# A change to a kernel

A Trainium2 kernel in raw Bass. Each change is traced through the code before it is run; then its result is given, and at the end why.

## The inputs

From the reference program:

~~~python
kernel_name = 'mk_conv_preact_d4_conv_nhwc96_e064d3'
~~~

The reference program's inputs, by name, type and shape:

~~~text
x: float32 [8, 64, 64, 96]
L0_conv_in_proj_w: float32 [384, 96]
L0_conv_conv_w: float32 [192, 1, 3, 3]
L0_conv_conv_b: float32 [192]
L0_conv_x_proj_w: float32 [4, 48, 192]
L0_conv_dt_proj_w: float32 [4, 192, 16]
L0_conv_dt_proj_b: float32 [4, 192]
L0_conv_A_logs: float32 [768, 16]
L0_conv_Ds: float32 [768]
L0_conv_ln_gamma: float32 [192]
L0_conv_ln_beta: float32 [192]
L0_conv_out_proj_w: float32 [96, 192]
L1_conv_in_proj_w: float32 [384, 96]
L1_conv_conv_w: float32 [192, 1, 3, 3]
L1_conv_conv_b: float32 [192]
L1_conv_x_proj_weight: float32 [4, 38, 192]
L1_conv_dt_projs_weight: float32 [4, 192, 6]
L1_conv_dt_projs_bias: float32 [4, 192]
L1_conv_A_logs: float32 [768, 16]
L1_conv_Ds: float32 [768]
L1_conv_out_norm_w: float32 [192]
L1_conv_out_norm_b: float32 [192]
L1_conv_out_proj_w: float32 [96, 192]
L2_conv_in_proj_w: float32 [384, 96]
L2_conv_conv_w: float32 [192, 1, 3, 3]
L2_conv_conv_b: float32 [192]
L2_conv_x_proj_w: float32 [4, 38, 192]
L2_conv_dt_projs_w: float32 [4, 192, 6]
L2_conv_dt_projs_b: float32 [4, 192]
L2_conv_A_logs: float32 [4, 192, 16]
L2_conv_Ds: float32 [4, 192]
L2_conv_ln_g: float32 [192]
L2_conv_ln_b: float32 [192]
L2_conv_out_proj_w: float32 [96, 192]
L3_conv_W_in: float32 [384, 96]
L3_conv_conv_w: float32 [192, 3]
L3_conv_conv_b: float32 [192]
L3_conv_W_x: float32 [38, 192]
L3_conv_W_dt: float32 [192, 6]
L3_conv_b_dt: float32 [192]
L3_conv_A_log: float32 [192, 16]
L3_conv_D: float32 [192]
L3_conv_W_out: float32 [96, 192]
~~~

## The kernel

This version passes the check below. Parts that the changes do not touch are left out, as marked.

~~~python
from contextlib import ExitStack
import numpy as np
import concourse.bass as bass
from concourse import mybir
F32 = mybir.dt.float32
BF16 = mybir.dt.bfloat16
ALU = mybir.AluOpType
ACT = mybir.ActivationFunctionType
P = 128
NBATCH, SIDE, DM = 8, 64, 96
L = SIDE * SIDE
DI = 2 * DM
NS = 16
RMAX = 16
PAIRS = NBATCH // 2
TILES = 3
BANK = 512
BANKS_L = L // BANK
ROWS_PER_BANK = BANK // SIDE
CH = 1024
HALVES = CH // BANK
NCH = L // CH
PAD = SIDE + 2
GN_EPS = LN_EPS = 1e-5
KINDS = ["cross", "snake", "cross", "causal"]
DIRS = {"cross": 4, "snake": 4, "causal": 1}
SEQS = {"cross": 2, "snake": 2, "causal": 1}
STEPS = TILES * NS
QUADS, GROUP = 4, 32
UNITS = STEPS // 2
TILE_UNITS = UNITS // TILES
PAIRS_OF_GROUPS = UNITS // QUADS
# ... lines 33 to 51 stand in the diff
        return [(slice(0, SIDE), natural[:, a:b, :])]
    lo, hi = SIDE - 1 - a, SIDE - 1 - b
    flipped = natural[:, lo:(hi if hi >= 0 else None):-1, 1::2]
    return [(slice(0, None, 2), natural[:, a:b, 0::2]), (slice(1, None, 2), flipped)]
def column_order(kind, image):
    if kind != "snake":
        return [(slice(0, SIDE), image.rearrange("p h w -> p w h"))]
    return [(slice(0, None, 2), image[:, 0::2, :].rearrange("p h w -> p w h")),
            (slice(1, None, 2), image[:, 1::2, ::-1].rearrange("p h w -> p w h"))]
def both_orders(kind, image, col):
    if kind != "snake":
        return [(col[:, :, :], image.rearrange("p h w -> p w h"))]
    E, O, down, odd = slice(0, None, 2), slice(1, None, 2), slice(SIDE - 1, None, -2), slice(SIDE - 2, None, -2)
    parts = [(E, E, E, E), (O, E, down, O), (O, O, O, odd), (E, O, odd, down)]
    return [(col[:, cw, ch], image[:, h, w].rearrange("p h w -> p w h")) for cw, ch, h, w in parts]
def stage_semaphores(nc, ctx, names):
    return {n: ctx.enter_context(nc.semaphore(n)) for n in names.split()}
# ... lines 69 to 72 left out
def to_channels_stage(nc, T, x_in, x_t):
    names = ("tokens_in0 tokens_in1 transposed copied tokens_used stored0 stored1")
    blocks = L // P
    BANKS = 4
    with ExitStack() as ctx:
        sem = stage_semaphores(nc, ctx, names)
        tokens = [ctx.enter_context(nc.sbuf_tensor(f"tokens{j}", [P, blocks, DM], F32)) for j in range(2)]
        chan = [ctx.enter_context(nc.sbuf_tensor(f"chan{j}", [DM, L], F32)) for j in range(2)]
        ps = ctx.enter_context(nc.psum_tensor("ps_t", [P, BANKS, BANK], F32))
        tokens_in, stored = [sem["tokens_in0"], sem["tokens_in1"]], [sem["stored0"], sem["stored1"]]
        with nc.Block() as block:
# ... lines 84 to 99 left out
            def _(pe):
                for b in range(NBATCH):
                    pe.wait_ge(tokens_in[b % 2], 16 * (b // 2 + 1))
                    for c in range(BANKS_L):
# ... lines 104 to 106 left out
                        for j in range(4):
                            mm = pe.transpose(ps[0:DM, n % BANKS, j * P:(j + 1) * P], tokens[b % 2][:, 4 * c + j, :],
                                              T["ident"][:, :])
                            if j == 3:
                                mm.then_inc(sem["transposed"], 1)
                    pe.wait_ge(sem["transposed"], (b + 1) * BANKS_L)
                    pe.sem_inc(sem["tokens_used"], 1)
# ... lines 114 to 124 left out
def setup_stage(nc, T, W, layers, neg_a):
    names = ("logs_in exp_done neg_done stored")
    with ExitStack() as ctx:
        sem = stage_semaphores(nc, ctx, names)
        cols = [DIRS[KINDS[n]] * TILES * NS for n in layers]
# ... lines 130 to 151 left out
def expand_stage(nc, kind, T, W, x_t, useq, zgate):
    K = SEQS[kind]
    causal = kind == "causal"
    TAPS = 3 if causal else 9
    PE_TAPS = 0 if causal else 2
# ... lines 157 to 165 left out
    with ExitStack() as ctx:
        sem = stage_semaphores(nc, ctx, names)
        def sb(name, shape, dt=F32):
            return ctx.enter_context(nc.sbuf_tensor(name + W["tag"], shape, dt))
# ... lines 170 to 180 left out
        ps = ctx.enter_context(nc.psum_tensor("ps_e" + W["tag"], [P, 3, BANK], F32))
        psg = ctx.enter_context(nc.psum_tensor("ps_g" + W["tag"], [P, BANK], F32))
        pst = ctx.enter_context(nc.psum_tensor("ps_t" + W["tag"], [P, 2, 2, BANK], F32))
# ... lines 184 to 202 left out
        with nc.Block() as block:
# ... lines 204 to 234 left out
            def _(pe):
# ... lines 236 to 243 left out
                def project(s, which, m, blocks=range(BANKS_L)):
# ... lines 245 to 248 left out
                    for c in blocks:
                        cols = slice(c * BANK, (c + 1) * BANK)
# ... lines 251 to 254 left out
                        bank = ps[:, (m + c) % 3, :]
                        if t != 1:
                            mm = pe.matmul(bank, win[:, o:o + P], xn[half][:, t // 2, cols], start=True, stop=True)
                        else:
                            for b in range(2):
                                mm = pe.matmul(bank[64 * b:64 * b + 64, :], win[:, o + P:o + DI],
                                               xn[half][:, b, cols], start=True, stop=True)
                        mm.then_inc(sem["ps_full"], 1)
                def add_taps(s, j):
# ... lines 264 to 270 left out
                    for a in range(2):
                        r = PIECE_ROWS * j + ROWS_PER_BANK * a
                        for n in range(PE_TAPS):
                            mm = pe.matmul(pst[:, j % 2, a, :], diag[:, t * PE_TAPS + n, :],
# ... lines 275 to 309 left out
            def _(act):
# ... lines 311 to 313 left out
                def normalise(p, half):
                    act.wait_ge(sem["scale_ready"], p + 1)
                    for b in range(2):
                        act.activation(xn[half][:, b, :], xn[half][:, b, :], ACT.Identity, bias=nbias[:, b:b + 1],
                                       scale=rstd[:, b:b + 1]).then_inc(sem["normed"], 1)
# ... lines 319 to 333 left out
                def take_gate(s, m):
                    n = turns.index(("gate", s))
                    slot_free(n)
                    dst = image(ready[n % 2])
# ... lines 338 to 399 left out
            def _(dve):
# ... lines 401 to 422 left out
                def invert(p):
# ... lines 424 to 426 left out
                    dve.scalar_tensor_tensor(out=nbias[:], in0=gmean[:], scalar=-1.0, in1=rstd[:], op0=ALU.mult,
                                             op1=ALU.mult).then_inc(sem["scale_ready"], 1)
                def weight(t, tap):
                    return convw[:, t * TAPS + tap:t * TAPS + tap + 1]
                def begin(s, j):
# ... lines 432 to 447 left out
                    dve.scalar_tensor_tensor(out=image(acc[s % TILES])[:, a:b, :], in0=tap_view(t, PE_TAPS, a, b),
                                             scalar=weight(t, PE_TAPS),
                                             in1=pst[:, j % 2].rearrange("p a (h w) -> p (a h) w", w=SIDE),
                                             op0=ALU.mult, op1=ALU.add).then_inc(sem["started"], 1)
# ... lines 452 to 493 left out
def scan_stage(nc, kind, T, W, useq, neg_a, yseq, bcdram, splitdram):
    K = DIRS[kind]
    both_ways = K > 1
    G = SEQS[kind] * PAIRS
    NC = K * PAIRS * NCH
    BODY_CHUNKS = 2
    BS = BODY_CHUNKS * STEPS
    BODY_TILES = BODY_CHUNKS * TILES
    H_START = 4
    BU = BODY_CHUNKS * UNITS
    BODY_PAIRS = BODY_CHUNKS * PAIRS_OF_GROUPS
    on_pool = [v for v in range(BU) if v % TILE_UNITS in POOL_UNITS]
    PB = len(on_pool)
# ... lines 507 to 514 stand in the diff
        return v // QUADS
    def batch_of(v):
        return v // BATCH_UNITS % 2
    def c_count(v):
        return 64 * (v // BATCH_UNITS + 1)
    def b_count(k):
        return 64 * (k // B_RING + 1)
    def delta_count(j):
        return 128 * (j // DELTA_RING + 1)
    def du_count(j):
        return 128 * (j // DU_RING + 1)
    C_BODY = 64 * 2 * BODY_CHUNKS
    B_BODY = 64 * PB // B_RING
    DELTA_BODY = 128 * BODY_PAIRS // DELTA_RING
    DU_BODY = 128 * BODY_PAIRS // DU_RING
# ... lines 530 to 535 left out
    with ExitStack() as ctx:
        sem = stage_semaphores(nc, ctx, names)
        def sb(name, shape, dt=F32):
            return ctx.enter_context(nc.sbuf_tensor(name + W["tag"], shape, dt))
        def ring(name, n, shape=(P, CH), dt=F32):
            return [sb(f"{name}{j}", list(shape), dt) for j in range(n)]
        pick = sb("pick", [96, 2 * QUADS, P], BF16)
        dd = ring("dd", 2, (P, TILES, P))
        u, wx, wdt = ring("u", 2, (P, TILES, CH)), ring("wx", 2, (P, TILES, 96)), ring("wdt", 2, (32, TILES, P))
        bdt, na, bc = ring("bdt", 2, (P, TILES)), ring("na", 2, (P, TILES * NS)), ring("bc", 2, (96, CH), BF16)
        flat = sb("flat", [P, FLAT])
        split = sb("split", [P, 3, FLAT], BF16)
        rows = sb("rows", [64, CH])
        dts = ring("dts", 2, (32, CH))
        relu, ex, log, excess = (sb(name, [P, CH]) for name in ("relu", "ex", "log", "excess"))
        delta, du, ybuf = sb("delta", [P, CH + 1]), sb("du", [P, CH]), sb("ybuf", [P, CH])
        delta4, du4 = ring("delta4_", DELTA_RING, (P, 2, CH)), ring("du4_", DU_RING, (P, 2, CH + 1))
        decay = ring("decay", DECAY_RING)
        h = ring("h", H_RING, (P, 2, CH + 1))
        c4, b4 = ring("c4_", QUADS), ring("b4_", B_RING)
        made = ring("made", MADE_RING, (P, 2, CH))
        c_in = [sem[f"c_in{j}"] for j in range(QUADS)]
        b_in = [sem[f"b_in{j}"] for j in range(B_RING)]
# ... lines 559 to 566 stand in the diff
        def backward(q):
            return both_ways and q % 2 == 1
        def chunk_and_direction(i, q):
            if not both_ways:
                return i * BODY_CHUNKS + q, (i * BODY_CHUNKS + q) // (PAIRS * NCH)
            if not backward(q):
                return i, i // (PAIRS * NCH)
            return (i // NCH) * NCH + ((i % NCH) * -1 + (NCH - 1)), i // (PAIRS * NCH) + SEQS[kind]
        with nc.Block() as block:
            @block.sync
            def _(sp):
                def load(i, q):
                    C, k = chunk_and_direction(i, q)
                    sp.dma_start(dd[q][:], W["dd"][k]).then_inc(sem["x_full"], 16)
                    sp.dma_start(u[q][:], useq[C].rearrange("t q l -> q t l")).then_inc(sem["x_full"], 16)
                    sp.dma_start(wx[q][:], W["wx"][k]).then_inc(sem["x_full"], 16)
                    sp.dma_start(wdt[q][:], W["wdt"][k]).then_inc(sem["x_full"], 16)
                    sp.dma_start(bdt[q][:], W["bdt"][k]).then_inc(sem["x_full"], 16)
                def load_decay(i, q):
                    sp.dma_start(na[q][:], neg_a[chunk_and_direction(i, q)[1]]).then_inc(sem["na_in"], 16)
                def store_rows(C, q):
                    sp.wait_ge(sem["rows_saved"], C * HALVES + HALVES)
                    sp.dma_start(bcdram[q], rows[:]).then_inc(sem["rows_stored"], 16)
# ... lines 590 to 593 left out
                def store_split(C):
                    sp.wait_ge(sem["split_lo"], C + 1)
                    sp.dma_start(splitdram.rearrange("c (p f) -> p c f", f=FLAT), split[:])\
                        .then_inc(sem["split_stored"], 16)
                def load_bc(C, q):
                    sp.wait_ge(sem["split_stored"], C * 16 + 16)
                    sp.dma_start(bc[q][:], splitdram.rearrange("c (r l) -> (c r) l", l=CH)).then_inc(sem["bc_in"], 16)
                def load_quad(dst, signal, v, base):
                    q = v // UNITS % BODY_CHUNKS
                    for j in range(QUADS):
                        row = base + NS * batch_of(v) + QUADS * (v % QUADS) + j
                        sp.dma_start(dst[GROUP * j:GROUP * j + GROUP, :],
                                     bcdram[q, row:row + 1, :].broadcast_to((GROUP, CH))).then_inc(signal, 16)
                def load_c(v):
                    load_quad(c4[v % QUADS], c_in[v % QUADS], v, 2 * NS)
                def load_b(k):
                    load_quad(b4[k % B_RING], b_in[k % B_RING], on_pool[k % PB] + BU * (k // PB), 0)
                def spread_pair(dst, signal, src, j, at=0):
                    first = 2 * GROUP * (j % 2)
                    for c in range(2):
                        for r in range(QUADS):
                            sp.dma_start(dst[GROUP * r:GROUP * r + GROUP, c, at:at + CH],
                                         src[first + GROUP * c:first + GROUP * c + GROUP, :])\
                                .then_inc(signal, 16)
                def spread_delta(j):
                    spread_pair(delta4[j % DELTA_RING], delta_in[j % DELTA_RING], delta[:, 1:], j)
                def spread_du(j):
                    spread_pair(du4[j % DU_RING], du_in[j % DU_RING], du, j, 1)
                def store_y(i, C0, T_):
                    q, t = T_ // TILES, T_ % TILES
                    sp.wait_ge(sem["y_copied"], C0 * TILES + (T_ + 2))
# ... lines 625 to 631 stand in the diff
                    if v >= BU:
                        return
                    n, T_ = v % TILE_UNITS, v // TILE_UNITS
# ... lines 635 to 644 stand in the diff
                    if n == DU_OUT_AT[1]:
                        spread_du(2 * T_ + 3)
                    if n == DELTA_OUT_AT[0]:
                        sp.wait_ge(sem["delta_ready"], C0 * TILES + (T_ + 2))
                        spread_delta(2 * T_ + 2)
                    if n == DELTA_OUT_AT[1]:
                        spread_delta(2 * T_ + 3)
                def chunk_work(i, C0, v):
                    q, n = v // UNITS, v % UNITS
                    Q = (q + 1) % BODY_CHUNKS
                    I = i if q + 1 < BODY_CHUNKS else (i + 1) % (NC // BODY_CHUNKS)
                    if n == LOAD_AT:
                        sp.wait_ge(sem["reduced"], C0 * UNITS + (q * UNITS + H_RING + REDUCE_LAG - (TILE_UNITS - 1 - SKIP_AT)))
# ... lines 658 to 669 left out
                sp.dma_start(pick[:], W["pick"].bitcast(BF16)).then_inc(sem["pick_in"], 16)
                store_rows(0, 0)
                load_flat(0, 0)
                sp.wait_ge(sem["delta_ready"], 1)
# ... lines 674 to 677 left out
                sp.wait_ge(sem["du_ready"], 1)
                for j in range(2):
                    spread_du(j)
                for k in range(B_RING):
                    load_b(k)
                store_split(0)
                load_bc(0, 0)
                for v in range(Y_STORE + 1):
                    after_gate(0, 0, v)
                with sp.Fori(0, NC // BODY_CHUNKS) as i:
                    C0 = i * BODY_CHUNKS
                    for v in range(Y_STORE + 1, BU + Y_STORE + 1):
# ... lines 690 to 696 stand in the diff
                    sp.wait_ge(sem[name], 16 * (NC + 1))
                bodies = NC // BODY_CHUNKS
                for g in range(QUADS):
                    sp.wait_ge(c_in[g], bodies * C_BODY + c_count(g))
                for k in range(B_RING):
                    sp.wait_ge(b_in[k], bodies * B_BODY + b_count(k))
                for j in range(2):
                    sp.wait_ge(delta_in[j], bodies * DELTA_BODY + delta_count(j))
                    sp.wait_ge(du_in[j], bodies * DU_BODY + du_count(j))
# ... lines 706 to 724 stand in the diff
                    if a == 0 and s == 0:
                        pe.wait_ge(sem["x_full"], C * 80 + 80)
                    mm = pe.matmul(psc[0:96, HALF[a]], wx[q][:, s, :], u[q][:, s, HALF[a]],
                                   start=(s == 0), stop=(s == TILES - 1))
                    if s == TILES - 1:
                        mm.then_inc(sem["proj_full"], 1)
                def project_delta(seen, q, t, a):
                    pe.wait_ge(sem["dts_ready"], seen * HALVES + (a + 1))
                    pe.wait_ge(sem["rows_saved"], seen * HALVES + (a + 1))
                    pe.matmul(psc[:, HALF[a]], wdt[q][:, t, :], dts[q][:, HALF[a]], start=True, stop=True)\
# ... lines 735 to 752 stand in the diff
                def remainder(C):
                    pe.wait_ge(sem["flat_in"], C * 16 + 16)
                    pe.wait_ge(sem["split_hi"], C + 1)
                    pe.matmul(psc[:, 0:FLAT], T["ident"][:, :], flat[:], start=True, stop=False, skip_group_check=True)
                    pe.matmul(psc[:, 0:FLAT], T["less_bf"][:, :], split[:, 0, :], start=False, stop=False,
                              skip_group_check=True).then_inc(sem["rest_ready"], 1)
                def less_mid(C):
                    pe.wait_ge(sem["split_mid"], C + 1)
                    pe.matmul(psc[:, 0:FLAT], T["less_bf"][:, :], split[:, 1, :], start=False, stop=True,
                              skip_group_check=True).then_inc(sem["lo_ready"], 1)
                def reduce(C0, v):
                    pe.wait_ge(sem["gated"], C0 * UNITS + (v + 1 + REDUCE_LAG))
                    if v % TILE_UNITS == 0:
                        pe.wait_ge(sem["y_copied"], C0 * TILES + (v // TILE_UNITS + 1))
# ... lines 767 to 780 stand in the diff
                pe.wait_ge(sem["zeroed"], H_RING)
                for cols in HALF:
                    mm = pe.matmul(psy[:, cols], T["ident"][:, :], h[0][:, 0, cols], start=True, stop=True)
                mm.then_inc(sem["reduced"], H_RING)
                for a in range(HALVES):
                    for s in range(TILES):
                        project_x(0, 0, a, s)
                for a in range(HALVES):
                    project_delta(0, 0, 0, a)
                for term in range(4):
                    for a in range(HALVES):
                        add_up(0, term, a)
                psc_free(0)
# ... lines 794 to 814 stand in the diff
                        for j, at in enumerate(XDBL_AT):
                            if (t, n) == at:
                                if j == 0:
                                    psc_free(C0 * TILES + after)
                                project_x(C0 + (q + 1), (q + 1) % BODY_CHUNKS, j // TILES, j % TILES)
                        if (t, n) == REST_AT:
                            psc_free(C0 * TILES + after)
                            remainder(C0 + (q + 1))
                        if (t, n) == LESS_MID_AT:
                            less_mid(C0 + (q + 1))
                        if s % 2 == 1:
                            reduce(C0, s // 2 - REDUCE_LAG)
                for v in range(REDUCE_LAG):
# ... lines 828 to 842 stand in the diff
                    dve.wait_ge(sem["decay_ready"], S + (s + 1))
                    v = s // 2
                    if s % 2 == 0:
                        dve.wait_ge(sem["reduced"], C0 * UNITS + (v + 1 + REDUCE_LAG))
                        dve.wait_ge(sem["state_saved"], C0 * UNITS + (v + 1))
                    if s == 0:
                        dve.wait_ge(sem["state_zeroed"], g + 1)
                    k = s % STEPS
                    order = slice(None, None, -1) if backward(q) else slice(None)
                    first = state[:, q if both_ways else 0, k:k + 1]
                    out = h[v % H_RING][:, s % 2, 1:]
                    if v in on_pool:
                        p = on_pool.index(v)
                        dve.wait_ge(sem["pool_multiplied"], body * PB + (p + 1))
                        dve.tensor_tensor_scan(out, slot[s % 2][:, order], made[p % MADE_RING][:, s % 2, order],
                                               first, ALU.mult, ALU.add).then_inc(sem["h_ready"], 1)
                    else:
                        dve.wait_ge(sem["b_multiplied"], body * by_vector(BS - 1) + by_vector(s))
                        dve.tensor_tensor_scan(out, decay[s % DECAY_RING][:, order], slot[s % 2][:, order],
                                               first, ALU.mult, ALU.add).then_inc(sem["h_ready"], 1)
                dve.sem_inc(sem["h_ready"], H_START)
# ... lines 864 to 876 stand in the diff
            def _(act):
                def decay_of(i, s):
                    i, s = i + s // BS, s % BS
                    q, t, n = place(s)
                    C = i * BODY_CHUNKS
                    S = C * STEPS + s
                    j = pair_of(s // 2)
                    if s % (2 * QUADS) == 0:
                        act.wait_ge(delta_in[j % DELTA_RING], i * DELTA_BODY + delta_count(j))
                    if t == 0 and n == 0:
                        act.wait_ge(sem["na_in"], C * 16 + 16 * (q + 1))
                    k = s % STEPS
                    if s // 2 in on_pool:
                        act.wait_ge(sem["h_ready"], S + (H_START - 1))
# ... lines 891 to 898 stand in the diff
                    act.wait_ge(sem["h_ready"], C0 * STEPS + (2 * v + 2 + H_START))
                    q = v // UNITS
                    act.copy(state[:, q if both_ways else 0, k:k + 2], h[v % H_RING][:, :, CH])\
                        .then_inc(sem["state_saved"], 1)
                def copy_projected(C, q, a, count):
                    act.wait_ge(sem["proj_full"], count)
                    act.wait_ge(sem["rows_stored"], C * 16)
                    act.copy(rows[:, HALF[a]], psc[0:64, HALF[a]]).then_inc(sem["rows_saved"], 1)
                    act.copy(dts[q][:, HALF[a]], psc[64:96, HALF[a]]).then_inc(sem["dts_ready"], 1)
                def parts(A, q, t, count):
                    act.wait_ge(sem["proj_full"], count)
                    bias = bdt[q][:, t:t + 1]
                    act.activation(relu[:], psc[:], ACT.Relu, bias=bias).then_inc(sem["relu_ready"], 1)
                    act.activation(ex[:], psc[:], ACT.Abs, bias=bias).then_inc(sem["abs_ready"], 1)
                def exponential(A):
                    act.wait_ge(sem["abs_ready"], A + 1)
                    act.activation(ex[:], ex[:], ACT.Exp, scale=-1.0).then_inc(sem["exp_ready"], 1)
                    act.wait_ge(sem["exp_ready"], A + 1)
                    act.activation(excess[:], ex[:], ACT.Identity, bias=1.0)\
                        .then_inc(sem["one_plus_ready"], 1)
                def logarithm(A):
                    act.wait_ge(sem["exp_ready"], A + 1)
                    act.activation(log[:], ex[:], ACT.Ln, bias=1.0).then_inc(sem["log_ready"], 1)
                def correction(A):
                    act.wait_ge(sem["one_plus_ready"], A + 1)
                    act.activation(excess[:], excess[:], ACT.Identity, bias=1.0, scale=-1.0)\
                        .then_inc(sem["excess_ready"], 1)
# ... lines 926 to 932 stand in the diff
                def first_part(C):
                    act.wait_ge(sem["flat_in"], C * 16 + 16)
                    act.wait_ge(sem["split_stored"], C * 16)
                    act.copy(split[:, 0, :], flat[:]).then_inc(sem["split_hi"], 1)
                def second_part(C):
                    act.wait_ge(sem["rest_ready"], C + 1)
                    act.copy(split[:, 1, :], psc[:, 0:FLAT]).then_inc(sem["split_mid"], 1)
                def last_part(C):
                    act.wait_ge(sem["lo_ready"], C + 1)
# ... lines 942 to 952 stand in the diff
                    act.copy(rows[:, HALF[a]], psc[0:64, HALF[a]]).then_inc(sem["rows_saved"], 1)
                    act.copy(dts[0][:, HALF[a]], psc[64:96, HALF[a]]).then_inc(sem["dts_ready"], 1)
                parts(0, 0, 0, 2 * HALVES)
                exponential(0)
                logarithm(0)
                correction(0)
                take_delta(0, 0)
                act.wait_ge(sem["flat_in"], 16)
                act.copy(split[:, 0, :], flat[:]).then_inc(sem["split_hi"], 1)
                second_part(0)
                last_part(0)
                for s in range(AHEAD):
                    decay_of(0, s)
                per_g = (2 if both_ways else 1) * NCH // BODY_CHUNKS
                with act.Fori(0, G) as g:
                    act.wait_ge(sem["h_ready"], g * (per_g * BS) + H_START)
                    act.wait_ge(sem["state_saved"], g * (per_g * BU) + H_RING)
                    act.copy(state[:].rearrange("p a k -> p (a k)"), T["zeros"][:, :]).then_inc(sem["state_zeroed"], 1)
                    with act.Fori(0, per_g) as half:
                        i = g * per_g + half
                        C0 = i * BODY_CHUNKS
                        for s in range(BS):
                            q, t, n = place(s)
                            after = s // NS + 1
# ... lines 977 to 988 left out
                            if n == PARTS_AT:
                                count = base + 2 * HALVES + (HALVES if t == 0 else HALVES * (t + 2))
# ... lines 991 to 1005 left out
                            if late:
                                decay_of(i, s + AHEAD)
                        save(C0, BU - 1)
                copy_y(NC, 0, BODY_CHUNKS - 1)
            @block.gpsimd
            def _(pool):
                def gate(C0, body, v):
                    pool.wait_ge(sem["h_ready"], C0 * STEPS + (2 * v + 2 + H_START))
                    g = v % QUADS
                    if v % BATCH_UNITS < QUADS:
                        pool.wait_ge(c_in[g], body * C_BODY + c_count(v))
                    both = h[v % H_RING]
                    order = slice(None, None, -1) if backward(v // UNITS) else slice(None)
# ... lines 1019 to 1032 stand in the diff
                    pool.wait_ge(b_in[k % B_RING], i * B_BODY + b_count(k))
                    pool.wait_ge(du_in[j % DU_RING], i * DU_BODY + du_count(j))
                    pool.tensor_tensor(made[k % MADE_RING][:], du4[j % DU_RING][:, :, 1:],
# ... lines 1036 to 1047 stand in the diff
        clear(nc, sem)
def merge_stage(nc, kind, T, W, useq, yseq, zgate, x_t, out, last):
    K = DIRS[kind]
    norm = kind != "causal"
    assert not (last and norm)
    names = ("w_in job_in0 job_in1 job_in2 job_in3 paired total_step x_in x_free gate_in0 gate_in1 "
             "centred_full squared copied var_full rooted inverted spread normed affine gated "
             "out_full out_stored x_done x_stored taken turned job_in4 job_in5 job_in6 job_in7 block_in0 block_in1")
    NB = BANKS_L
    DEPTH = 4
    jobs = [(w, t, c) for t in range(TILES) for w in (("row", "col") if K > 1 else ("row",)) for c in range(NCH)]
# ... lines 1059 to 1071 left out
    with ExitStack() as ctx:
        sem = stage_semaphores(nc, ctx, names)
# ... lines 1074 to 1077 left out
        def sb(name, shape, dt=F32):
            return ctx.enter_context(nc.sbuf_tensor(name + W["tag"], shape, dt))
# ... lines 1080 to 1095 left out
        cent = ctx.enter_context(nc.psum_tensor("cent" + W["tag"], [P, TILES, BANK], F32))
        scale = ctx.enter_context(nc.psum_tensor("scale" + W["tag"], [P, TILES, BANK], F32))
        outp = ctx.enter_context(nc.psum_tensor("outp" + W["tag"], [P, 2, BANK], F32))
# ... lines 1099 to 1113 left out
        with nc.Block() as block:
            @block.sync
            def _(sp):
                def load_job(pair, count, j):
                    w, t, c = jobs[j]
                    s = j % DEPTH
                    if last:
                        to = count % 2
                        if j == 0 and count:
                            sp.wait_ge(sem["gated"], (count - 1) * NB + 2)
                        sp.dma_start(total[to][:, t, c * CH:(c + 1) * CH], y_v[0, pair, c, t]).then_inc(y_in[to][c], 16)
# ... lines 1125 to 1129 left out
                    first = 0 if w == "row" else 1
# ... lines 1131 to 1178 left out
            def _(pe):
                def centre(p, c, half):
# ... lines 1181 to 1183 left out
                    for d in range(TILES):
                        for n, s in enumerate(MATES[d]):
                            mm = pe.matmul(cent[:, d, :], centre_by[:, s, d, :],
# ... lines 1187 to 1189 left out
                def variance(p, c):
                    pe.wait_ge(sem["squared"], p * NB + (c + 1))
                    pe.wait_ge(sem["normed"], p * NB + (c + 1))
                    for s in range(TILES):
                        mm = pe.matmul(scale[0:96, 0, :], average_by[:, s, :], sq[:, s, :], start=(s == 0),
                                       stop=(s == TILES - 1))
                    mm.then_inc(sem["var_full"], 1)
                def spread(p, c):
                    pe.wait_ge(sem["inverted"], p * NB + (c + 1))
                    for s in range(TILES):
                        rows = slice(32 * s, 32 * s + 2)
                        mm = pe.matmul(scale[:, s, :], spread_by[rows, :], root[rows, :], start=True, stop=True)
                    mm.then_inc(sem["spread"], 1)
                def project(p, c):
# ... lines 1204 to 1211 left out
                    if not last:
# ... lines 1213 to 1215 left out
                        for b in range(2):
                            rows = slice(64 * b, 64 * b + 64)
                            mm = pe.matmul(outp[0:DM, b, :], wo[rows, DM:2 * DM], g[rows, 1, :],
                                           start=False, stop=True)
                    else:
# ... lines 1221 to 1223 left out
                        for b in range(2):
                            rows = slice(64 * b, 64 * b + 64)
                            pe.matmul(outs[c % 2][0:DM, b, :], wo[rows, DM:2 * DM], g[rows, 1, :],
                                      start=False, stop=False)
                        for b in range(2):
                            mm = pe.matmul(outs[c % 2][0:DM, b, :], T["ident"][0:DM, 0:DM],
                                           xb[c % 2][:, b, :], start=False, stop=True)
                    mm.then_inc(sem["out_full"], 1)
                def turn(p, c):
                    pe.wait_ge(sem["taken"], p * NB + (c + 3))
                    pe.wait_ge(sem["x_done"], p * NB + (c + 1))
                    for b in range(2):
                        for j in range(4):
                            mm = pe.transpose(cent[:, b, j * DM:(j + 1) * DM], oc[c % 2][:, b, j * P:(j + 1) * P],
# ... lines 1238 to 1266 left out
            def _(act):
# ... lines 1268 to 1279 left out
                def gain(p, c):
                    act.wait_ge(sem["normed"], p * NB + (c + 2))
                    for t in range(TILES):
                        act.activation(tn[c % 2][:, t, :], tn[c % 2][:, t, :], ACT.Identity, bias=lnb[:, t:t + 1],
                                       scale=lng[:, t:t + 1]).then_inc(sem["affine"], 1)
# ... lines 1285 to 1319 left out
            def _(dve):
                def add_job(count, j):
# ... lines 1322 to 1328 left out
                    if w == "row":
# ... lines 1330 to 1334 left out
                        here = acc[:, c * CH:(c + 1) * CH]
# ... lines 1336 to 1403 left out
def build(nc, args, out, layers=(0, 1, 2, 3)):
    names = ("win", "convw", "convb", "wx", "wdt", "bdt", "a_log", "dd", "lng", "lnb", "wo")
    shared = {k: args[k] for k in ("pick", "centre", "average", "spread")}
    W = {n: {"tag": f"_{n}", **shared, **{k: args[f"{k}{n}"] for k in names}} for n in layers}
# ... lines 1408 to 1410 left out
    yseq = nc.dram_tensor("yseq", [chunks, TILES, P, CH], F32, kind="Internal").ap()
# ... lines 1412 to 1416 left out
    with ExitStack() as ctx:
        T = {}
        for name, shape, dt in (("ident", [P, P], F32), ("group", [DM, DM], F32),
                                ("eps", [P, 1], F32), ("zeros", [P, 2 * TILES * NS], F32),
                                ("less_bf", [P, P], BF16), ("fold", [P, GROUP], F32)):
            T[name] = ctx.enter_context(nc.sbuf_tensor(f"t_{name}", shape, dt))
        loaded = ctx.enter_context(nc.semaphore("tables_in"))
        filled = ctx.enter_context(nc.semaphore("tables_filled"))
# ... lines 1425 to 1439 left out
        for n in layers:
            kind = KINDS[n]
            count = SEQS[kind] * PAIRS * NCH
# ... lines 1443 to 1448 left out
def by_quads(a):
    K = a.shape[0]
    a = a.reshape(K, 2, 2, GROUP, TILES, QUADS, QUADS)
    return a.transpose(6, 3, 0, 4, 1, 5, 2).reshape(P, K * STEPS)
def constants():
# ... lines 1454 to 1459 left out
    pick = np.zeros((3, 2, NS, 2, QUADS, QUADS, GROUP), np.uint16)
# ... lines 1461 to 1469 left out
    return {
        "ident": np.eye(P, dtype=np.float32),
        "pick": pick.reshape(96, 2 * QUADS, P),
        "fold": np.tile(np.eye(GROUP, dtype=np.float32), (QUADS, 1)),
# ... lines 1474 to 1478 left out
def layer_arrays(n, w):
    K = DIRS[KINDS[n]]
# ... lines 1481 to 1484 left out
    for b in range(2):
        rows = slice(64 * b, 64 * b + 64)
# ... lines 1487 to 1528 left out
def kernel(**inputs):
# ... lines 1530 to 1533 left out
    args = {k: nc.dram_tensor(f"in_{k}", a.shape, mybir.dt.from_np(a.dtype), kind="ExternalInput").ap()
# ... lines 1535 to 1539 left out
~~~

## The check

Each version is built for the chip and then run in the instruction-level simulator with its race detector on. The run must end, and the outputs must be finite and agree with the reference within bounds. A version can fail by a data race, a semaphore race, a deadlock, NaN or inf, wrong values, a read of memory that it has not written, or a refusal by the build. The simulator fills memory that was never written with NaN and refuses most reads of bytes that still belong to an earlier tile.

## Change 1, to the kernel above

~~~diff
--- before.py
+++ after.py
@@ -33,19 +33,19 @@
 BATCH_UNITS = UNITS // 2
 POOL_UNITS, POOL_LEAD = (2, 5, 7), 2
 H_RING, DECAY_RING, DELTA_RING, DU_RING, B_RING, MADE_RING = 4, 3, 3, 2, 2, 2
-AHEAD, REDUCE_LAG = 2, 2
+AHEAD, FILL_LAG, REDUCE_LAG = 2, 2, 2
 FLAT = 2 * NS * CH // P
-DELTA_AT = (0, 1)
+DELTA_AT = (1, 1)
 PARTS_AT, EXP_AT, LOG_AT, CORRECTION_AT, TAKE_AT = 2, 3, 4, 5, 8
-SUM_AT = (4, 4, 5, 5, 6, 6, 7, 7)
+SUM_AT = (3, 3, 5, 5, 5, 5, 7, 7)
 COPY_Y_AT = 4
-XDBL_AT = [(0, 10), (0, 10), (0, 11), (0, 12), (0, 13), (0, 14)]
-SAVE_AT = [(0, 12), (0, 15)]
-HI_AT, REST_AT, MID_AT, LESS_MID_AT, LO_AT = (1, 9), (1, 10), (1, 11), (1, 12), (1, 13)
-DU_AT, Y_STORE = 4, 1
+XDBL_AT = [(0, 11), (0, 11), (0, 11), (0, 13), (0, 13), (0, 13)]
+SAVE_AT = [(0, 12), (0, 14)]
+HI_AT, REST_AT, MID_AT, LESS_MID_AT, LO_AT = (1, 10), (1, 11), (1, 12), (1, 13), (1, 14)
+DU_AT, Y_STORE = 5, 1
 SKIP_AT = 5
-DELTA_OUT_AT, DU_OUT_AT = (3, 4), (4, 7)
-LOAD_AT, ROWS_STORE_AT, FLAT_AT, SPLIT_STORE_AT, BC_AT = 2, 6, 8, 13, 15
+DELTA_OUT_AT, DU_OUT_AT = (3, 6), (4, 7)
+LOAD_AT, ROWS_STORE_AT, FLAT_AT, SPLIT_STORE_AT, BC_AT = 2, 8, 10, 16, 18
 def first_order(kind, natural, rows=(0, SIDE)):
     a, b = rows
     if kind != "snake":
@@ -507,8 +507,6 @@
     assert PB % B_RING == 0 and PB % MADE_RING == 0 and BU % H_RING == 0 and BODY_PAIRS % DELTA_RING == 0 and BODY_PAIRS % DU_RING == 0
     def place(s):
         return s // STEPS, s // NS % TILES, s % NS
-    def filled(v):
-        return v + 1 - sum(w <= v for w in on_pool)
     def by_vector(s):
         return s + 1 - sum((2 * v <= s) + (2 * v + 1 <= s) for v in on_pool)
     def pair_of(v):
@@ -559,8 +557,7 @@
         delta_in = [sem[f"delta_in{j}"] for j in range(DELTA_RING)]
         du_in = [sem[f"du_in{j}"] for j in range(DU_RING)]
         state = sb("state", [P, 2, TILES * NS])
-        slots = ctx.enter_context(nc.psum_tensor("slots" + W["tag"], [P, 2, CH], F32))
-        slot = [slots[:, j, :] for j in range(2)]
+        slot = [ctx.enter_context(nc.psum_tensor(f"slot{j}" + W["tag"], [P, CH], F32)) for j in range(2)]
         psc = ctx.enter_context(nc.psum_tensor("psc" + W["tag"], [P, CH], F32))
         psy = ctx.enter_context(nc.psum_tensor("psy" + W["tag"], [P, CH], F32))
         HALF = [slice(a * BANK, (a + 1) * BANK) for a in range(HALVES)]
@@ -625,7 +622,11 @@
                     here = chunk_and_direction(i, q)[0]
                     if backward(q):
                         here = here + SEQS[kind] * PAIRS * NCH
-                    sp.dma_start(yseq[here, t], ybuf[:]).then_inc(sem["y_stored"], 16)
+                    halves = yseq[here, t].rearrange("(r p) (a f) -> a p r f", r=2, a=HALVES)
+                    for a in range(HALVES):
+                        sp.dma_start(halves[HALVES - 1 - a if backward(q) else a],
+                                     ybuf[2 * GROUP * a:2 * GROUP * a + 2 * GROUP, :].rearrange("p (r f) -> p r f", r=2))\
+                            .then_inc(sem["y_stored"], 16)
                 def after_gate(i, C0, v):
                     if v % TILE_UNITS == Y_STORE and v >= TILE_UNITS:
                         store_y(i, C0, v // TILE_UNITS - 1)
@@ -635,10 +636,10 @@
                     new_c, new_b = v % BATCH_UNITS >= BATCH_UNITS - QUADS, v in on_pool
                     if new_c or new_b or n == DU_OUT_AT[1]:
                         sp.wait_ge(sem["gated"], C0 * UNITS + (v + 1 + REDUCE_LAG))
+                    if new_b:
+                        load_b(on_pool.index(v) + B_RING)
                     if new_c:
                         load_c(v + QUADS)
-                    if new_b:
-                        load_b(on_pool.index(v) + B_RING)
                     if n == DU_OUT_AT[0]:
                         sp.wait_ge(sem["du_ready"], C0 * TILES + (T_ + 2))
                         spread_du(2 * T_ + 2)
@@ -690,7 +691,7 @@
                         after_gate(i, C0, v)
                         if v < BU:
                             chunk_work(i, C0, v)
-                sp.wait_ge(sem["y_stored"], 16 * (NC * TILES + 2))
+                sp.wait_ge(sem["y_stored"], 32 * (NC * TILES + 2))
                 sp.wait_ge(sem["x_full"], 80 * (NC + 1))
                 sp.wait_ge(sem["na_in"], 16 * (NC + 1))
                 for name in ("rows_stored", "flat_in", "split_stored", "bc_in"):
@@ -706,19 +707,19 @@
                 sp.wait_ge(delta_in[2], bodies * DELTA_BODY)
             @block.tensor
             def _(pe):
-                def fill_b(C0, v, first=False):
-                    body, v = v // BU, v % BU
-                    q = v // UNITS
-                    if v in on_pool:
+                def fill_b(C0, s, first=False):
+                    body, s = s // BS, s % BS
+                    q, t, n = place(s)
+                    if s // 2 in on_pool:
                         return
-                    S = (C0 + body * BODY_CHUNKS) * STEPS + 2 * v
-                    if v % UNITS == 0:
+                    S = (C0 + body * BODY_CHUNKS) * STEPS + s
+                    if t == 0 and n == 0:
                         pe.wait_ge(sem["bc_in"], (C0 + body * BODY_CHUNKS) * 16 + 16 * (q + 1))
                     if not first:
                         pe.wait_ge(sem["h_ready"], S + (H_START - 1))
-                    rows_of = batch_of(v) * QUADS + v % QUADS
+                    rows_of = batch_of(s // 2) * QUADS + s // 2 % QUADS
                     for cols in HALF:
-                        mm = pe.matmul(slot[0][:, cols], pick[:, rows_of, :], bc[q % 2][:, cols],
+                        mm = pe.matmul(slot[s % 2][:, cols], pick[:, rows_of, :], bc[q % 2][:, cols],
                                        start=True, stop=True)
                     mm.then_inc(sem["b_full"], 1)
                 def project_x(C, q, a, s):
@@ -735,18 +736,19 @@
                         .then_inc(sem["proj_full"], 1)
                 def psc_free(A):
                     pe.wait_ge(sem["delta_ready"], A + 1)
+                    pe.wait_ge(sem["du_ready"], A + 1)
                 def add_up(A, term, a):
                     if term == 0 and a == 0:
                         pe.wait_ge(sem["relu_ready"], A + 1)
                         pe.wait_ge(sem["abs_ready"], A + 1)
                     if term == 1 and a == 0:
+                        pe.wait_ge(sem["exp_ready"], A + 1)
+                    if term == 2 and a == 0:
                         pe.wait_ge(sem["log_ready"], A + 1)
-                    if term == 2 and a == 0:
+                    if term == 3 and a == 0:
                         pe.wait_ge(sem["excess_ready"], A + 1)
-                    if term == 3 and a == 0:
-                        pe.wait_ge(sem["exp_ready"], A + 1)
                     mm = pe.matmul(psc[:, HALF[a]], T["ident"][:, :],
-                                   (relu, log, excess, ex)[term][:, HALF[a]], start=(term == 0), stop=(term == 3),
+                                   (relu, ex, log, excess)[term][:, HALF[a]], start=(term == 0), stop=(term == 3),
                                    skip_group_check=True)
                     if term == 3 and a == HALVES - 1:
                         mm.then_inc(sem["summed"], 1)
@@ -767,14 +769,16 @@
                     if v % TILE_UNITS == SKIP_AT:
                         q, t = v // UNITS % BODY_CHUNKS, v // TILE_UNITS % TILES
                         order = slice(None, None, -1) if backward(q) else slice(None)
-                        for cols in HALF:
-                            pe.matmul(psy[:, cols], dd[q][:, t, :], u[q][:, t, order][:, cols], start=False, stop=False,
-                                      skip_group_check=True)
-                    first = 2 * GROUP * (pair_of(v) % 2)
-                    for cols in HALF:
+                        for r in range(2):
+                            chans = slice(2 * GROUP * r, 2 * GROUP * r + 2 * GROUP)
+                            for a, cols in enumerate(HALF):
+                                pe.matmul(psy[2 * GROUP * a:2 * GROUP * a + 2 * GROUP, HALF[r]], dd[q][:, t, chans],
+                                          u[q][:, t, order][:, cols], start=False, stop=False, skip_group_check=True)
+                    bank = HALF[pair_of(v) % 2]
+                    for a, cols in enumerate(HALF):
                         for c in range(2):
-                            rows = slice(first + GROUP * c, first + GROUP * c + GROUP)
-                            mm = pe.matmul(psy[rows, cols], T["fold"][:, :], h[v % H_RING][:, c, cols],
+                            rows = slice(2 * GROUP * a + GROUP * c, 2 * GROUP * a + GROUP * c + GROUP)
+                            mm = pe.matmul(psy[rows, bank], T["fold"][:, :], h[v % H_RING][:, c, cols],
                                            start=(v % QUADS == 0), stop=(v % QUADS == QUADS - 1),
                                            skip_group_check=True)
                     mm.then_inc(sem["reduced"], 1)
@@ -794,21 +798,23 @@
                 remainder(0)
                 less_mid(0)
                 pe.wait_ge(sem["pick_in"], 16)
-                fill_b(0, 0, first=True)
+                for s in range(FILL_LAG):
+                    fill_b(0, s, first=True)
                 with pe.Fori(0, NC // BODY_CHUNKS) as i:
                     C0 = i * BODY_CHUNKS
                     for s in range(BS):
-                        if s % 2 == 0:
-                            fill_b(C0, s // 2 + 1)
+                        if s % 2 == 1:
+                            fill_b(C0, s - 1 + FILL_LAG)
+                            fill_b(C0, s + FILL_LAG)
                         q, t, n = place(s)
                         after = s // NS + 1
-                        if n in DELTA_AT:
-                            a = DELTA_AT.index(n)
-                            if a == 0 and t == 0:
-                                psc_free(C0 * TILES + s // NS)
-                            if a == 0 and t == 2:
-                                pe.wait_ge(sem["split_lo"], C0 + (q + 2))
-                            project_delta(C0 + (q + (t > 0)), after // TILES % BODY_CHUNKS, after % TILES, a)
+                        for a, at in enumerate(DELTA_AT):
+                            if n == at:
+                                if a == 0 and t == 0:
+                                    psc_free(C0 * TILES + s // NS)
+                                if a == 0 and t == 2:
+                                    pe.wait_ge(sem["split_lo"], C0 + (q + 2))
+                                project_delta(C0 + (q + (t > 0)), after // TILES % BODY_CHUNKS, after % TILES, a)
                         for j, at in enumerate(SUM_AT):
                             if n == at:
                                 add_up(C0 * TILES + after, j // HALVES, j % HALVES)
@@ -828,15 +834,23 @@
                     reduce(NC, v - REDUCE_LAG)
             @block.vector
             def _(dve):
-                def multiply(C0, body, v):
-                    dve.wait_ge(sem["b_full"], body * filled(BU - 1) + filled(v))
-                    dve.wait_ge(sem["h_ready"], C0 * STEPS + (2 * v + H_START))
-                    j = pair_of(v)
-                    if v % QUADS == 0 or v % QUADS == 1 and v - 1 in on_pool:
+                def delta_u(i, T_):
+                    q, t = T_ // TILES % BODY_CHUNKS, T_ % TILES
+                    dve.wait_ge(sem["summed"], i * BODY_TILES + (T_ + 1))
+                    dve.wait_ge(sem["x_full"], i * (80 * BODY_CHUNKS) + 80 * (T_ // TILES + 1))
+                    if T_:
+                        for j in (2 * T_ - 2, 2 * T_ - 1):
+                            dve.wait_ge(du_in[j % DU_RING], i * DU_BODY + du_count(j))
+                    dve.tensor_tensor(du[:], psc[:], u[q][:, t, :], ALU.mult).then_inc(sem["du_ready"], 1)
+                def multiply(C0, body, s):
+                    q, t, n = place(s)
+                    count = by_vector(s)
+                    dve.wait_ge(sem["b_full"], body * by_vector(BS - 1) + count)
+                    j = pair_of(s // 2)
+                    if s // 2 % QUADS == 0 or s // 2 % QUADS == 1 and s // 2 - 1 in on_pool and s % 2 == 0:
                         dve.wait_ge(du_in[j % DU_RING], body * DU_BODY + du_count(j))
-                    dve.tensor_tensor(slots[:, ::-1, :], du4[j % DU_RING][:, ::-1, 1:],
-                                      slots[:, 0:1, :].broadcast_to((P, 2, CH)), ALU.mult)\
-                        .then_inc(sem["b_multiplied"], 2)
+                    dve.tensor_tensor(slot[s % 2][:], du4[j % DU_RING][:, s % 2, 1:], slot[s % 2][:], ALU.mult)\
+                        .then_inc(sem["b_multiplied"], 1)
                 def scan(C0, body, s, g):
                     q, t, n = place(s)
                     S = C0 * STEPS
@@ -864,13 +878,17 @@
                 for j in range(H_RING):
                     dve.memset(h[j][:], 0.0).then_inc(sem["zeroed"], 1)
                 per_g = (2 if both_ways else 1) * NCH // BODY_CHUNKS
+                delta_u(0, 0)
                 with dve.Fori(0, G) as g:
                     with dve.Fori(0, per_g) as half:
                         body = g * per_g + half
                         C0 = body * BODY_CHUNKS
                         for v in range(BU):
+                            if v % TILE_UNITS == DU_AT:
+                                delta_u(body, v // TILE_UNITS + 1)
                             if v not in on_pool:
-                                multiply(C0, body, v)
+                                multiply(C0, body, 2 * v)
+                                multiply(C0, body, 2 * v + 1)
                             scan(C0, body, 2 * v, g)
                             scan(C0, body, 2 * v + 1, g)
             @block.scalar
@@ -891,8 +909,8 @@
                         dst = slot[s % 2]
                     else:
                         act.wait_ge(sem["h_ready"], S + (H_START - DECAY_RING + 1))
-                        dst = decay[s % DECAY_RING][:]
-                    act.activation(dst, delta4[j % DELTA_RING][:, s % 2, :], ACT.Exp, scale=na[q][:, k:k + 1])\
+                        dst = decay[s % DECAY_RING]
+                    act.activation(dst[:], delta4[j % DELTA_RING][:, s % 2, :], ACT.Exp, scale=na[q][:, k:k + 1])\
                         .then_inc(sem["decay_ready"], 1)
                 def save(C0, v):
                     k = 2 * (v % UNITS)
@@ -926,7 +944,6 @@
                 def take_delta(A, T_, i=None):
                     act.wait_ge(sem["summed"], A + 1)
                     if i is not None:
-                        act.wait_ge(sem["du_ready"], A)
                         for j in (2 * T_ - 2, 2 * T_ - 1):
                             act.wait_ge(delta_in[j % DELTA_RING], i * DELTA_BODY + delta_count(j))
                     act.copy(delta[:, 1:], psc[:]).then_inc(sem["delta_ready"], 1)
@@ -942,11 +959,12 @@
                     act.copy(split[:, 2, :], psc[:, 0:FLAT]).then_inc(sem["split_lo"], 1)
                 def copy_y(C0, T_, q):
                     act.wait_ge(sem["reduced"], C0 * UNITS + (T_ * TILE_UNITS + H_RING + REDUCE_LAG))
-                    act.wait_ge(sem["y_stored"], C0 * (16 * TILES) + 16 * (T_ + 1))
+                    act.wait_ge(sem["y_stored"], C0 * (32 * TILES) + 32 * (T_ + 1))
                     order = slice(None, None, -1) if backward(q) else slice(None)
-                    act.copy(ybuf[:], psy[:, order]).then_inc(sem["y_copied"], 1)
+                    act.copy(ybuf[:].rearrange("p (r f) -> p r f", r=2),
+                             psy[:].rearrange("p (r f) -> p r f", r=2)[:, :, order]).then_inc(sem["y_copied"], 1)
                 act.sem_inc(sem["state_saved"], H_RING)
-                act.sem_inc(sem["y_stored"], 32)
+                act.sem_inc(sem["y_stored"], 64)
                 act.preload_act_table_set("natural_log_exp_and_others")
                 for a in range(HALVES):
                     act.wait_ge(sem["proj_full"], a + 1)
@@ -1019,14 +1037,6 @@
                     pool.tensor_tensor(both[:, :, 0:CH], both[:, :, 1:],
                                        c4[g][:, order].unsqueeze(1).broadcast_to((P, 2, CH)), ALU.mult)\
                         .then_inc(sem["gated"], 1)
-                def delta_u(i, T_):
-                    q, t = T_ // TILES % BODY_CHUNKS, T_ % TILES
-                    pool.wait_ge(sem["delta_ready"], i * BODY_TILES + (T_ + 1))
-                    pool.wait_ge(sem["x_full"], i * (80 * BODY_CHUNKS) + 80 * (T_ // TILES + 1))
-                    if T_:
-                        for j in (2 * T_ - 2, 2 * T_ - 1):
-                            pool.wait_ge(du_in[j % DU_RING], i * DU_BODY + du_count(j))
-                    pool.tensor_tensor(du[:], delta[:, 1:], u[q][:, t, :], ALU.mult).then_inc(sem["du_ready"], 1)
                 def multiply(i, v):
                     k = on_pool.index(v % BU) + PB * (v // BU)
                     j = pair_of(v)
@@ -1036,12 +1046,9 @@
                                        b4[k % B_RING][:].unsqueeze(1).broadcast_to((P, 2, CH)), ALU.mult)\
                         .then_inc(sem["pool_multiplied"], 1)
                 pool.sem_inc(sem["gated"], REDUCE_LAG)
-                delta_u(0, 0)
                 with pool.Fori(0, NC // BODY_CHUNKS) as i:
                     C0 = i * BODY_CHUNKS
                     for v in range(BU):
-                        if v % TILE_UNITS == DU_AT:
-                            delta_u(i, v // TILE_UNITS + 1)
                         if v + POOL_LEAD in on_pool:
                             multiply(i, v + POOL_LEAD)
                         gate(C0, i, v)
~~~

### Trace

1. The diff, hunk by hunk.
- Constants: `FILL_LAG` added; `DELTA_AT`, `SUM_AT`, `XDBL_AT`, `SAVE_AT`, the split places, `DU_AT`, `DELTA_OUT_AT` and the SP places move.
- `filled` is dropped. `slots` [P,2,CH] becomes two PSUM tensors [P,CH].
- `store_y`: two DMAs per tile, `y_stored` grows by 32. `load_b` and `load_c` swap. The final wait becomes `32 * (NC * TILES + 2)`.
- `fill_b`: one step at a time, into `slot[s % 2]`.
- `psc_free`: also waits for `du_ready`. `add_up`: order relu, ex, log, excess.
- `reduce`: `psy` holds the channel pair in the bank and the time half in the partitions.
- PE loop: two fills on odd steps, both `project_delta` calls at n = 1.
- DVE: `delta_u` from `psc`, one `multiply` per step.
- ACT: `dst[:]`, no `du_ready` wait in `take_delta`, new `copy_y` view, preload 64.
- Pool: `delta_u` removed.

2. PSUM space. Each `slot` is 1024 fp32 = 4096 bytes = two banks. The total is 2+2 for the slots, 2 for `psc` and 2 for `psy`, so 8 banks, as before. SBUF is unchanged.

3. Slot reuse. `fill_b(s)` waits for `h_ready` at S + 3. With the preload of 4, scan r brings the count to r + 5, so the wait means scan s-2 is done, the last reader of `slot[s % 2]`. Fill 2 waits for 5 and fill 3 for 6. s = 4, 5 is unit 2, in `POOL_UNITS`, and returns. Fill 6 waits for 9, so scan 4, which read the decay that ACT put in slot 0, is done. In the last body s = BS-1 fills steps 0 and 1 of the next body, waiting for NC·48+3 and NC·48+4; the final `h_ready` is NC·48+4. It ends.

4. `b_full` and `b_multiplied`. `by_vector(s)` counts non-pool steps up to s. Fills and multiplies now add 1 each, and `multiply` and `scan` use the same count per body. The prologue fills 0 and 1, so counts 1 and 2 exist for `multiply(0)` and `multiply(1)`. The scan still waits for `b_multiplied`, so it does not rely on DVE order for its read. The removed `h_ready` wait in `multiply` protected the other slot, which each multiply no longer writes; the fill's own wait covers the slot it does write.

5. Does fill lockstep deadlock? On odd s, PE waits for scan s unless the next unit is in `POOL_UNITS`. Scan of unit v needs `reduced` v+3, which is reduce(v-4). PE at s = 2v-1 has done reduce(v-3) by its end, and reduce(v-4) in the odd step before. Scan 11 (unit 5) needs reduce(1), done at s = 7, and PE asks for it at s = 11. Closed.

6. `add_up`. Term 0 waits for both ACT reads of `psc`. Term 1 reads `ex` after `exp_ready`, term 2 `log` after `log_ready`, term 3 `excess` after `excess_ready`, where correction has finished. PE meets them at n = 3, 5, 5, 7; ACT produces them at 2, 3, 4, 5. ACT needs only scans that earlier fills allow. The next tile's `parts` writes `relu` and `ex` after `proj_full`, raised by a matmul behind these. The Trainium skill (TensorE page) says MATMULs complete in program order. Closed.

7. `delta_u` on DVE. It reads `psc` (PSUM) and `u` (SBUF), one PSUM input, and writes SBUF: legal. It waits for `summed`, so both halves are written. At v = 5 it needs `summed` from PE n = 7; PE there needs scan 7, already behind DVE. `du` may be overwritten only after both earlier spreads: for tile 1, j = 0, 1 wait for 128 each, exactly the prologue's 8 DMAs. For tile 6, j = 10, 11 wait for 768 in body 0, which equals `DU_BODY`.

8. Can PE overwrite `psc` under that read? At t = 0 `project_delta` follows `psc_free`. At t = 1 it follows the `psc_free` before `project_x` at (0,11). At t = 2 it follows the `psc_free` before `remainder` at (1,11). Every one now waits for `du_ready`. At n = 11 DVE has passed v = 5. No circle.

9. SP around `du_ready`. At n = 4 SP waits for the `du` that DVE makes at v = 5. DVE needs unit 5's `b4`, loaded before, and nothing SP issues later. The spread overwrites `du4[0]`, read by units 0 to 3. Multiplies 0, 1 and 3 precede `delta_u` on DVE, and scan 2 waited for `pool_multiplied`. At n = 7 `gated` covers units 4 to 7 for `du4[1]`. `u[Q]` is reloaded after SP has passed `du_ready` for its last tile.

10. Are the two reads of `psc` ordered? `take_delta` and `delta_u` both wait for `summed` and neither waits for the other. In the prologue ACT and DVE can start together on the same two banks. No byte is written, so the data do not conflict. The Trainium skill (PSUM page) says that on the chip ACT read against DVE read of one bank × quadrant also raises a collision and can return wrong data. Whether the check's detector counts two reads is not shown. This stays open, and would occur at the first tile.

11. `take_delta` without `du_ready`. That wait guarded `delta` against the Pool read, now removed. The remaining readers are the spreads, covered by `delta_in`. Closed by those waits.

12. `psy`. For v = 0 four matmuls start bank 0 in rows 0-31, 32-63, 64-95, 96-127, each a whole quadrant × bank, so no start clears another's bits. v = 4 does the same in bank 1. At v = 5 the skip matmuls add with `start=False` to both banks, already started. Rows 64a..64a+63 of bank r receive channels 64r.. at time half a, from both skip and fold. v = -2 and -1 use bank 1, set by the identity matmuls. v = 8 waits for `y_copied`.

13. Output mapping. `copy_y` keeps (r, f). The store sends rows 64a..+63 to `a p r f`, channel 64r+p. Backward: scan time 512a+f is natural time 512(1-a) + 511-f; `order` reverses f and `HALVES - 1 - a` swaps halves. Shapes are [64,2,512] on both sides.

14. `y_stored`. The preload is 64. Copy T_ = 2 waits for 96, that is both DMAs of tile 0, with no later store issued. Six stores per body give 32(3·NC+2) at the end. Equal.

15. Moved places. Rows are saved at (0,14), unit 7, stored at unit 8, flat at 10, read at (1,10), unit 13. Split at (1,14), unit 15, is stored at 16 and loaded at 18, before the next chunk's fill. `DELTA_OUT_AT[1]` = 6 comes after the gated wait of v = 5, so pair 2T's `delta4` slot is free. The bodies of some SP and ACT calls are left out. The load/store swap keeps both behind the same `gated` wait.

16. Weighing. Counts, layout and slot reuse all close. The riskiest new access is the DVE read of `psc` in `delta_u`; its overwrite is closed by `pe.wait_ge(sem["du_ready"], A + 1)`. The remaining danger is the unordered read by two engines in step 10, a bank conflict if the detector counts reads. The forecast is a pass, with that conflict as the main alternative.

Verdict before the run: it passes the check (chance of passing: 70 in 100).

### Result

The version failed with a data race.

~~~text
PsumBankConflict: PSUM bank conflict (core 0): DVE READ(psc_0) and the earlier Activation READ(psc_0) both use PSUM bank 4, partitions 0-31, and nothing orders them: the earlier instruction is Activation instruction #307 and engine DVE is only synchronized with Activation instructions through #306.
Prior Instruction I-5301 : ACT TensorCopy wait:S[summed]>=1 out=[dt.float32@delta_0_set+1:[[1025, 128], [1, 1024]]] in=[dt.float32@psc_0_set:[[1024, 128], [1, 1024]]]  update:S[delta_ready]++1
Current Instruction I-4204 : DVE TensorTensor wait:S[x_full]>=80 out=[dt.float32@du_0_set:[[1024, 128], [1, 1024]]] in=[dt.float32@psc_0_set:[[1024, 128], [1, 1024]], dt.float32@u0_0_set:[[3072, 128], [1, 1024]]] op=AluOpType.mult  update:S[du_ready]++1
~~~

## Trying a fix

Step 10 found it: ACT's copy in `take_delta`, instruction #307, and DVE's product in `delta_u` read `psc` on bank 4, both released by `summed`. One read must follow the other; `delta_u` can wait for `delta_ready`, which that copy raises.

~~~diff
--- before.py
+++ after.py
@@ -837,5 +837,5 @@
                 def delta_u(i, T_):
                     q, t = T_ // TILES % BODY_CHUNKS, T_ % TILES
-                    dve.wait_ge(sem["summed"], i * BODY_TILES + (T_ + 1))
+                    dve.wait_ge(sem["delta_ready"], i * BODY_TILES + (T_ + 1))
                     dve.wait_ge(sem["x_full"], i * (80 * BODY_CHUNKS) + 80 * (T_ // TILES + 1))
                     if T_:
~~~

The count is the same, and `delta_ready` follows `summed`, so both the PE write and ACT's read precede DVE's read; `psc_free` still holds PE back. The new risk is a circle: ACT copies at n = 8, likely needing scans no later than 9, which DVE issues before `delta_u` at v = 5. It closes. A fault in the new `psy` layout or the left-out lines could still show. Chance of passing: 83 in 100.

The patched version passed the check.

The pass confirms that the two reads of `psc` are now ordered and that the changed wait closes no circle; the patched version was not run on a chip. The patch cures the fault with no more order than needed. It gives up the overlap of ACT's copy with DVE's product, which the shared banks forbid, and keeps the rest of the change. No single hunk was tested alone. The try's bound of scan 9 for ACT at n = 8 rests on lines of the ACT loop that are left out; that the run ended bears out the absence of a circle, not the exact bound.

## Why change 1 failed

The deciding rule is on the Trainium skill's PSUM page: two engines may not use one bank × quadrant at once, reads against reads included. Before the change Pool read `delta[:, 1:]` from SBUF after `delta_ready`, so `delta_u` did not touch `psc`. On a chip that page measured `PSUM_COLLISION`, status 1004 and wrong data for overlapping ScalarE and VectorE reads.

The trace in hindsight. Step 10 reached the exact pair and tile, then left them open: "Whether the check's detector counts two reads is not shown." Step 16 turned that doubt into a forecast of a pass. The list of failures does not name a bank conflict, but the page cited in step 10 calls the overlap a hardware error. The missing order was certain in the code and only the detector's coverage was unknown, so it should have weighed towards a failure.

Step 9 has a small error: "DVE needs unit 5's `b4`, loaded before". `delta_u` stands ahead of the scans of unit 5 in the loop, so it needs only units through 4. The conclusion of no circle is unaffected. Step 15 speaks of a "load/store swap", but the two calls that change places, `load_b` and `load_c`, are both loads; that both stay behind the same `gated` wait holds.

Step 11's removed `du_ready` wait is also absent from the patched version, which passes; that fits its finding that the wait was no longer needed for `delta`.

To carry over. When an operand moves from SBUF to PSUM, look for every access by another engine to the same bank × quadrant, and require that one of the two accesses is ordered after the completion of the other, in either direction, directly or through a chain of waits. Two engines released by one upstream semaphore may collide even when both only read.
